# A change to a kernel

A Trainium2 kernel in Tile for eight cores. Each change is traced through the code before it is run; then its result is given, and at the end why.

## The reference

~~~python
import numpy as np
import jax
import jax.numpy as jnp
def _softmax(x, axis=-1):
    return jax.nn.softmax(x, axis=axis)
def _gelu(x):
    return jax.nn.gelu(x, approximate=True)
def _silu(x):
    return jax.nn.silu(x)
def _sigmoid(x):
    return jax.nn.sigmoid(x)
def _layernorm(x, axis=-1, eps=1e-05):
    m = jnp.mean(x, axis=axis, keepdims=True)
    v = jnp.var(x, axis=axis, keepdims=True)
    return (x - m) / jnp.sqrt(v + eps)
def _scatter_add(tgt, idx, src, axis=0):
    return tgt.at[idx].add(src)
def _segment_sum(src, seg, n):
    return jax.ops.segment_sum(src, seg, n)
kernel_name = 'mk_rec_standalone_d1_rec_r8_2b2dd8'
def setup_float32(seed: int=0):
    np.random.seed(seed)
    _w = jnp.asarray
    def _rec_inputs():
        import jax
        import jax.numpy as jnp
        _rk = jax.random.key(0)
        r_features = jax.random.uniform(jax.random.fold_in(_rk, 1), (1024, 2, 5128), jnp.float32, 0.0, 1)
        r_stm = 0.00782532 + 1.00527 * jax.random.normal(jax.random.fold_in(_rk, 2), (1024, 2, 1), jnp.float32)
        return (r_features, r_stm)
    r_features, r_stm = _rec_inputs()
    def _L0_rec_setup():
        import jax, jax.numpy as jnp
        import numpy as np
        B, P, NUM_FEATURES, M = (512, 2, 5128, 512)
        key = jax.random.key(0)
        ks = jax.random.split(key, 8)
        return {'features': jax.random.uniform(ks[0], (B, P, NUM_FEATURES), dtype=jnp.float32), 'stm': jax.random.normal(ks[1], (B, P, 1), dtype=jnp.float32), 'W_ft': jax.random.normal(ks[2], (M, NUM_FEATURES), dtype=jnp.float32) * 0.01, 'b_ft': jax.random.normal(ks[3], (M,), dtype=jnp.float32) * 0.01, 'W1': jax.random.normal(ks[4], (32, 2 * M), dtype=jnp.float32) * 0.05, 'b1': jax.random.normal(ks[5], (32,), dtype=jnp.float32) * 0.05, 'W2': jax.random.normal(ks[6], (1, 32), dtype=jnp.float32) * 0.1, 'b2': jax.random.normal(ks[7], (1,), dtype=jnp.float32) * 0.1}
    _L0_rec_all = _L0_rec_setup()
    _L0_rec_in = {k: v for k, v in _L0_rec_all.items() if k in ('W_ft', 'b_ft', 'W1', 'b1', 'W2', 'b2')}
    del _L0_rec_all
    return {'r_features': r_features, 'r_stm': r_stm, 'L0_rec_W_ft': _L0_rec_in['W_ft'], 'L0_rec_b_ft': _L0_rec_in['b_ft'], 'L0_rec_W1': _L0_rec_in['W1'], 'L0_rec_b1': _L0_rec_in['b1'], 'L0_rec_W2': _L0_rec_in['W2'], 'L0_rec_b2': _L0_rec_in['b2']}
def reference_float32(r_features, r_stm, L0_rec_W_ft, L0_rec_b_ft, L0_rec_W1, L0_rec_b1, L0_rec_W2, L0_rec_b2):
    import jax
    import jax.numpy as jnp
    def _L0_rec_ref(features, stm, W_ft, b_ft, W1, b1, W2, b2):
        import jax, jax.numpy as jnp
        import numpy as np
        B, P, NUM_FEATURES, M = (512, 2, 5128, 512)
        w = jnp.einsum('bpf,mf->bpm', features, W_ft) + b_ft
        accumulator = stm * w
        l1_x = jnp.clip(accumulator, 0.0, 1.0).reshape(features.shape[0], -1)
        l2_x = jnp.clip(l1_x @ W1.T + b1, 0.0, 1.0)
        return l2_x @ W2.T + b2
    y = _L0_rec_ref(r_features, r_stm, L0_rec_W_ft, L0_rec_b_ft, L0_rec_W1, L0_rec_b1, L0_rec_W2, L0_rec_b2)
    return y
_drawn_inputs = setup_float32
def setup_float32(seed=0):
    import zlib
    import numpy as np
    out = dict(_drawn_inputs(seed))
    spreads = {}
    factors = {'L0_rec_b_ft': 2.797}
    for name, (base, spread) in spreads.items():
        noise = np.random.default_rng([zlib.crc32(name.encode()), seed]).standard_normal(out[name].shape)
        drawn = base * np.exp(spread * noise) if base else spread * noise
        out[name] = jnp.asarray(drawn.astype(out[name].dtype))
    for name, factor in factors.items():
        out[name] = (out[name] * factor).astype(out[name].dtype)
    return out
def setup_inputs():
    return {k: jnp.asarray(v).astype(jnp.bfloat16) for k, v in setup_float32(0).items()}
def reference(**inputs):
    out = reference_float32(**{k: v.astype(jnp.float32) for k, v in inputs.items()})
    return jax.tree.map(lambda v: v.astype(jnp.bfloat16), out)
~~~

## The kernel

This version passes the check below.

~~~python
import contextlib
from concourse import bass, mybir
from concourse.replica_groups import get_hbm_peer
ALU = mybir.AluOpType
AF = mybir.ActivationFunctionType
BF = mybir.dt.bfloat16
F32 = mybir.dt.float32
ET = mybir.EngineType
HALF = 256
K = 2564
KS = 256
KREM = 4
BLK = 64
KN = KS + KREM
KQ = (K - KN) // 4
CHUNKS = (4, 5)
WPARTS = ((0, 1), (1, 1), (2, 1), (3, 1)), ((0, 2), (2, 2))
def input_shard_spec():
    pair = ("core_a", "core_b")
    return {"r_features": (pair, None, "hbm"), "r_stm": (pair, None, None), "L0_rec_W_ft": (None, "hbm")}
def kernel(tc, ins, outs):
    nc = tc.nc
    F = ins["r_features"][:, :, :].rearrange("b p k -> (b p) k")
    W = ins["L0_rec_W_ft"]
    Wg = W[:, :].rearrange("(g r) k -> r g k", r=32)
    W1 = ins["L0_rec_W1"]
    with tc.sbuf_pool(name="sb", bufs=1) as sb, tc.psum_pool(name="ps", bufs=1) as ps:
        accs = [ps.tile([128, 2, HALF], F32, name=f"accs{h}") for h in range(2)]
        acck = [ps.tile([128, HALF], F32, name=f"acck{m}") for m in range(4)]
        tps = [ps.tile([128, HALF], F32, name=f"tps{i}") for i in range(2)]
        cols = [slice(0, 192), slice(192, 256)]
        last_k = [acck[3][:, 0:192], tps[1][:, 0:64]]
        warm = sb.tile([128, 512], BF, name="warm")
        ident = sb.tile([128, 128], BF, name="ident")
        wn = sb.tile([128, 4, KN], BF, name="wn")
        fn = sb.tile([128, 4, KN], BF, name="fn")
        wnr = sb.tile([128, 2, 2, 2, 32], BF, name="wnr")
        fnr = sb.tile([128, 2, 128], BF, name="fnr")
        wnT = [[sb.tile([128, 256], BF, name=f"wnT{h}_{k}") for k in range(2)] for h in range(2)]
        fnT = [sb.tile([128, 2, 256], BF, name=f"fnT{k}") for k in range(2)]
        XF, XW, TF, TW = [], [], [], []
        for c, nb in enumerate(CHUNKS):
            spans = [(b, min(2, nb - b)) for b in range(0, nb, 2)]
            XF.append([sb.tile([128, 8, nb * BLK], BF, name=f"xf{c}_{h}") for h in range(2)])
            XW.append({(m, t): sb.tile([128, 4 * t, nb * BLK], BF, name=f"xw{c}_{m}") for m, t in WPARTS[c]})
            TF.append([[(b, n, sb.tile([128, n, 256, 2], BF, name=f"tf{c}_{h}_{b}"))
                        for b, n in (((0, 1), (1, 1), (2, 2)) if (c, h) == (0, 1) else spans)] for h in range(2)])
            TW.append([[(b, n, sb.tile([128, n, 128, 2], BF, name=f"tw{c}_{m}_{b}")) for b, n in (spans if c == 0 and m < 3 or m == 0 else [(0, nb)])] for m in range(4)])
        bias = sb.tile([128, 4], BF, name="bias")
        biasf = sb.tile([128, 4], F32, name="biasf")
        trf = sb.tile([128, 256], BF, name="trf")
        trw = sb.tile([128, 256], BF, name="trw")
        TS = [sb.tile([128, n, 256, 2], BF, name=f"ts{b}") for b, n, _ in TF[1][1]]
        x1 = sb.tile([128, 8, 32], BF, name="x1")
        t1 = sb.tile([128, 8, 32], BF, name="t1")
        stmb = sb.tile([128, HALF], BF, name="stmb")
        b1r = sb.tile([1, 32], BF, name="b1r")
        ones = sb.tile([1, 128], BF, name="ones")
        scr = sb.tile([1, 128], BF, name="scr")
        w2b = sb.tile([128, 33], BF, name="w2b")
        send = sb.tile([128, 4, HALF], BF, name="send")
        recvs = [sb.tile([128, HALF], BF, name=f"recvs{i}") for i in range(2)]
        recv = sb.tile([128, 4, HALF], BF, name="recv")
        z = [sb.tile([128, HALF], F32, name=f"z{m}") for m in range(4)]
        u = [send[:, 0, :]] + [sb.tile([128, HALF], BF, name=f"u{m}")[:] for m in range(1, 4)]
        l1x = [sb.tile([128, HALF], BF, name=f"l1x{m}") for m in range(4)]
        l2 = sb.tile([128, 33], BF, name="l2")
        prod = sb.tile([128, 33], BF, name="prod")
        col = sb.tile([128, 32], BF, name="col")
        mine = sb.tile([128, 32], BF, name="mine")
        every = sb.tile([4, 8, 32], BF, name="every")
        l1ps = tps[0][:, 0:32]
        order = {ET.PE, ET.DVE, ET.SP, ET.Activation}
        with (
            contextlib.ExitStack() as stack,
            nc.allow_non_contiguous_dma(reason="small parameter loads"),
        ):
            stack.enter_context(tc.manual_schedule(engines=order))
            nc.vector.memset(warm[:], 0.0)
            nc.gpsimd.memset(ident[:], 1.0)
            nc.gpsimd.affine_select(out=ident[:], in_=ident[:], compare_op=ALU.is_equal, fill=0.0, base=0,
                                    pattern=[[-1, 128]], channel_multiplier=1)
            nc.vector.memset(fnr[:], 0.0)
            nc.vector.memset(wnr[:], 0.0)
            def load_w(eng, c, part, c0, n, qs=range(4)):
                m, t = part
                for q in qs:
                    s = KN + KQ * q + c0
                    eng.dma_start(out=XW[c][part][32 * q:32 * q + 32, :, :], in_=Wg[:, 4 * m:4 * (m + t), s:s + n])
            def load_f(c, h, c0, n):
                src = F[bass.ds(offs[h], HALF), :].rearrange("(g r) k -> r g k", r=32)
                for q in range(4):
                    s = KN + KQ * q + c0
                    nc.sync.dma_start(out=XF[c][h][32 * q:32 * q + 32, :, :], in_=src[:, :, s:s + n])
            def natural(x):
                return x[:, 0:KN].rearrange("(t p) k -> p t k", p=128)
            for t in range(2):
                nc.scalar.dma_start(out=fn[:, 2 * t:2 * t + 2, 0:KN], in_=natural(F[256 * t:256 * t + 256, :]))
            for eng, t in ((nc.gpsimd, 0), (nc.scalar, 2)):
                eng.dma_start(out=wn[:, t:t + 2, 0:KN], in_=natural(W[128 * t:128 * t + 256, :]))
            vpar = nc.vector.snap(nc.vector.partition_id() % 2)
            slots = [nc.vector.snap(256 - vpar * 256), nc.vector.snap(vpar * 256)]
            gslots = [nc.vector.snap(64 - vpar * 64), nc.vector.snap(vpar * 64)]
            n = CHUNKS[0] * BLK
            par = nc.sync.snap(nc.sync.partition_id() % 2)
            offs = [nc.sync.snap(HALF - par * HALF), nc.sync.snap(par * HALF)]
            load_w(nc.scalar, 0, (0, 1), 0, n, (2, 3))
            nc.scalar.copy(scr[:], ident[0:1, :])
            for part in WPARTS[0]:
                load_w(nc.gpsimd, 0, part, 0, n, (0, 1))
                if part[0] == 0:
                    for t, x in ((ones, 1.0), (l2, 1.0), (col, 0.0)):
                        nc.gpsimd.memset(t[:], x)
            nc.gpsimd.dma_start(out=bias[:], in_=ins["L0_rec_b_ft"][:].rearrange("(m p) -> p m", p=128))
            load_f(0, 0, 0, n)
            for part in WPARTS[0][1:]:
                load_w(nc.sync, 0, part, 0, n, (2, 3))
            load_f(0, 1, 0, n)
            c0, n = n, CHUNKS[1] * BLK
            load_f(1, 0, c0, n)
            stm = ins["r_stm"][:, :, :].rearrange("b p o -> o (b p)")
            for part in WPARTS[1]:
                load_w(nc.sync, 1, part, c0, n)
                if part[0] == 0:
                    nc.sync.dma_start(out=stmb[:], in_=stm[:, bass.ds(offs[1], HALF)].to_broadcast([128, HALF]))
            load_f(1, 1, c0, n)
            nc.sync.dma_start(out=b1r[:], in_=ins["L0_rec_b1"][:].unsqueeze(0))
            nc.sync.dma_start(out=w2b[:, 0:32], in_=ins["L0_rec_W2"][:, :].to_broadcast([128, 32]))
            nc.sync.dma_start(out=w2b[:, 32:33], in_=ins["L0_rec_b2"][:].unsqueeze(1).to_broadcast([128, 1]))
            started = [set(), set()]
            def mm_s(m, lhsT, rhs):
                h = m // 2
                nc.tensor.matmul(accs[h][:, m % 2, :], lhsT=lhsT, rhs=rhs, start=not started[0] & {h}, stop=False, skip_group_check=True)
                started[0].add(h)
            def mm_k(m, lhsT, rhs, last=False):
                if m == 3:
                    for acc, c in zip(last_k, cols):
                        nc.tensor.matmul(acc, lhsT=lhsT, rhs=rhs[:, c], start=m not in started[1], stop=last, skip_group_check=True)
                    started[1].add(m)
                    return
                nc.tensor.matmul(acck[m][:], lhsT=lhsT, rhs=rhs, start=m not in started[1], stop=last, skip_group_check=True)
                started[1].add(m)
            def flip_pe(banks, src, h, dsts):
                for kt in range(2):
                    off = 256 * kt if len(banks) == 1 else 0
                    out = banks[kt % len(banks)].bitcast(BF)[:, off:off + 256]
                    for t in range(2):
                        nc.tensor.transpose(out[:, 128 * t:128 * t + 128], src[:, 2 * h + t, 128 * kt:128 * kt + 128], ident[:])
                    if len(banks) == 2:
                        nc.vector.tensor_copy(dsts[kt], out)
                if len(banks) == 1:
                    for kt in range(2):
                        nc.vector.tensor_copy(dsts[kt], banks[0].bitcast(BF)[:, 256 * kt:256 * kt + 256])
            def flip_w(banks, h):
                flip_pe(banks, wn, h, [t[:] for t in wnT[h]])
            def flip_f(banks, h):
                flip_pe(banks, fn, h, [t[:].rearrange("p s r -> p (s r)")[:, bass.ds(slots[h], 256)] for t in fnT])
            def flip_rem(bank, src, t):
                nc.tensor.transpose(bank.bitcast(BF)[:, 128 * t:128 * t + 128],
                                    src[:, t], ident[:])
            def spread_f(h):
                nc.vector.tensor_copy(fnr[:, :, bass.ds(gslots[h], 64)].rearrange("p i (g k) -> p i g k", g=2)[:, :, :, 0:KREM],
                                      fn[:, 2 * h:2 * h + 2, KS:KN].unsqueeze(2).to_broadcast([128, 2, 2, KREM]))
            def idle(n):
                for i in range(n):
                    nc.tensor.matmul(acck[3][:], lhsT=warm[:, 0:128], rhs=warm[:, 0:256], start=True, stop=True)
            def flip(dst, src, b, n):
                s = src[:, :, b * BLK:(b + n) * BLK].bitcast(F32).rearrange("p g (b r) -> p b g r", b=n)
                d = dst[:].rearrange("p b n two -> p b (n two)").bitcast(F32).rearrange("p b (g r) -> p b g r", r=32)
                nc.vector.transpose(d, s)
            def mm_nat(mm, h, m):
                for kt in range(2):
                    mm(m, wnT[m // 2][kt][:, 128 * (m % 2):128 * (m % 2) + 128], fnT[kt][:, h, :])
            def flips_w(c, m, spans=slice(None)):
                (first, t), = [p for p in WPARTS[c] if p[0] <= m < p[0] + p[1]]
                flips(TW[c][m][spans], XW[c][first, t][:, 4 * (m - first):4 * (m - first) + 4, :])
            def flips(dst, src):
                for b, n, t in dst:
                    flip(t, src, b, n)
            for h in range(2):
                nc.vector.memset(fnT[0][0:1].rearrange("p s r -> p (s r)")[:, bass.ds(slots[h], 2)], 0.0)
            idle(9)
            for h in range(2):
                spread_f(h)
            flip_f([t[:] for t in acck[0:2]], 0)
            flip_f([t[:] for t in acck[2:4]], 1)
            for i in range(2):
                nc.scalar.copy(wnr[:, i, :, :, 0:KREM], wn[:, i:4:2, KS:KN].unsqueeze(1).to_broadcast([128, 2, 2, KREM]))
            flip_w([t[:] for t in tps], 0)
            flip_w([accs[1][:].rearrange("p a b -> p (a b)")], 1)
            for m in range(2):
                mm_nat(mm_k, 1, m)
            for i in range(2):
                flip_rem(tps[0][:, 0:128], wnr[:].rearrange("p i f g k -> p i (f g k)"), i)
            for i in range(2):
                flip_rem(tps[0][:, 128:256], fnr, i)
            nc.scalar.copy(trw[:], tps[0][:].bitcast(BF)[:, 0:256])
            nc.scalar.copy(trf[:], tps[0][:].bitcast(BF)[:, 256:512])
            for m in range(2, 4):
                mm_nat(mm_k, 1, m)
            for m in range(4):
                mm_nat(mm_s, 0, m)
            def block(tiles, b):
                return next(t[:, b - b0] for b0, n, t in tiles if b0 <= b < b0 + n)
            def bulk(mm, c, h, ms, end=False, scaled=False, blocks=None):
                for m in ms:
                    for b in blocks or range(CHUNKS[c]):
                        tf = TS[b // 2][:, b % 2] if scaled else block(TF[c][h], b)
                        tw = block(TW[c][m], b)
                        for e in range(2):
                            kw = {"last": True} if end and (b + 1, e) == (CHUNKS[c], 1) else {}
                            mm(m, tw[:, :, e], tf[:, :, e], **kw)
            def rem(mm, m, q):
                lo, hi = 32 * q, 32 * q + KREM
                mm(m, trw[lo:hi, 128 * (m % 2):128 * (m % 2) + 128], trf[lo:hi, :])
            flips_w(0, 0)
            flips(TF[0][0], XF[0][0])
            for m in range(1, 4):
                flips_w(0, m)
            flips(TF[0][1], XF[0][1])
            for i in range(2):
                rem(mm_s, i, 0)
                rem(mm_s, 2 + i, 1)
                rem(mm_k, i, 2)
                rem(mm_k, 2 + i, 3)
            bulk(mm_s, 0, 0, range(4))
            for b in range(CHUNKS[0]):
                bulk(mm_k, 0, 1, range(4), blocks=(b,))
            flips(TF[1][0], XF[1][0])
            nc.vector.memset(every[:, 0, 0:2], 0.0)
            cc = stack.enter_context(tc.collective(replica_groups=[list(range(8))], shared_outs=[recv[:], every[:]], sems=2))
            got, done = cc.sems
            nc.gpsimd.tensor_copy(x1[:, 0, 0:2], TF[1][0][0][2][:, 0, 0, :])
            for q in range(4):
                nc.gpsimd.dma_start(out=x1[32 * q:32 * q + 32, :, :], in_=W1[:, :].rearrange("j (t f) -> j t f", t=8)[:, :, 32 * q:32 * q + 32])
            for m in range(2):
                flips_w(1, m)
            nc.scalar.copy(biasf[:], bias[:])
            nc.vector.scalar_tensor_tensor(acck[2][:], acck[2][:], biasf[:, 2:3], stmb[:], op0=ALU.add, op1=ALU.mult)
            flips_w(1, 2)
            for acc, c in zip(last_k, cols):
                nc.vector.scalar_tensor_tensor(acc, acc, biasf[:, 3:4], stmb[:, c], op0=ALU.add, op1=ALU.mult)
            flips_w(1, 3)
            nc.vector.transpose(t1[:].rearrange("p t j -> p (t j)"), x1[:].rearrange("p t j -> p (t j)"))
            flips(TF[1][1], XF[1][1])
            for (b, n, tf), ts in zip(TF[1][1], TS):
                eng = nc.vector if n == 2 else nc.gpsimd
                eng.tensor_tensor(ts[:], tf[:], stmb[:].unsqueeze(1).unsqueeze(3).to_broadcast([128, n, 256, 2]), op=ALU.mult)
            for h in range(2):
                bulk(mm_s, 1, 0, (2 * h, 2 * h + 1))
                nc.scalar.copy(send[:, 2 * h:2 * h + 2, :], accs[h][:, :, :])
            for arm in tc.SwitchCoreId([ET.Pool], n=128):
                peer = get_hbm_peer(arm.pa)
                cc.remote_dma(recv[:], send[:], remote_sem=got, pid=peer.peer_pid, routing_id=peer.peer_routing_id,
                              dma_engine_mask=peer.peer_dma_mask)
            def l1mm(m, last=False):
                for p in range(2):
                    nc.tensor.matmul(l1ps, lhsT=l1x[m][:].rearrange("f (b p) -> f p b", p=2)[:, p, :], rhs=t1[:, 4 * p + m, :],
                                     start=False, stop=last and p == 1)
            def clip(out, x):
                nc.vector.tensor_scalar(out, x, 0.0, 1.0, op0=ALU.max, op1=ALU.min)
            for m in (1, 0, 2):
                bulk(mm_k, 1, 1, (m,), end=True, scaled=m > 1)
                if m == 1:
                    cc.wait_inc(got, 16, acquire=[recv[:]], expected_ns=5000)
                    for i in (1, 0):
                        nc.gpsimd.tensor_tensor(recvs[i][:], recv[:, 2 + i, :], stmb[:], op=ALU.mult)
                    for acc, c in zip(last_k, cols):
                        nc.vector.tensor_tensor(acc, acc, recvs[1][:, c], op=ALU.add)
                if m < 2:
                    nc.vector.scalar_tensor_tensor(z[m][:], acck[m][:], biasf[:, m:m + 1], recv[:, m, :], op0=ALU.add, op1=ALU.add)
            nc.gpsimd.tensor_tensor(u[0], z[0][:], stmb[:], op=ALU.mult)
            nc.vector.tensor_tensor(u[1], z[1][:], stmb[:], op=ALU.mult)
            nc.vector.tensor_tensor(u[2], acck[2][:], recvs[0][:], op=ALU.add)
            clip(l1x[1][:], u[1])
            clip(l1x[2][:], u[2])
            clip(l1x[0][:], u[0])
            for i, (acc, c) in enumerate(zip(last_k, cols)):
                for b in range(CHUNKS[1]):
                    tw = block(TW[1][3], b)
                    for e in range(2):
                        nc.tensor.matmul(acc, lhsT=tw[:, :, e], rhs=TS[b // 2][:, b % 2, c, e], start=False,
                                         stop=(b + 1, e) == (CHUNKS[1], 1), skip_group_check=True)
                clip(l1x[3][:, c], acc)
            nc.tensor.matmul(l1ps, lhsT=ones[:], rhs=b1r[:], start=True, stop=False)
            for m in (1, 2, 0, 3):
                l1mm(m, last=m == 3)
            nc.vector.tensor_scalar(l2[:, 0:32], l1ps, 0.0, 1.0, op0=ALU.max, op1=ALU.min)
            nc.vector.scalar_tensor_tensor(prod[:], l2[:], 1.0, w2b[:], op0=ALU.mult, op1=ALU.mult, accum_out=col[:, 0:1])
            nc.vector.transpose(mine[:], col[:])
            rows = mine[:].rearrange("(q r) f -> q r f", r=32)[:, 0]
            cc.remote_dma_broadcast_einops(every[:], rows, remote_sem=done, repeat="R p f -> S p R f")
            cc.wait_inc(done, 16, acquire=[every[:]])
        nc.sync.dma_start(out=outs[0][:, :].flatten().rearrange("(r q f) -> q r f", r=8, q=4), in_=every[:])
~~~

## The check

Each version is built for the chip and then run in the instruction-level simulator with its race detector on. The run must end, and the outputs must be finite and agree with the reference within bounds. A version can fail by a data race, a semaphore race, a deadlock, NaN or inf, wrong values, a read of memory that it has not written, or a refusal by the build. The simulator fills memory that was never written with NaN and refuses most reads of bytes that still belong to an earlier tile. Tile gives a tile its slot at its first write; tiles of one tag take their slots in the order in which the code first writes them, while other ready work may be reordered; a deadlock over slots is found when the kernel is built.

## Change 1, to the kernel above

~~~diff
--- before.py
+++ after.py
@@ -106,17 +106,12 @@
             offs = [nc.sync.snap(HALF - par * HALF), nc.sync.snap(par * HALF)]
             load_w(nc.scalar, 0, (0, 1), 0, n, (2, 3))
             nc.scalar.copy(scr[:], ident[0:1, :])
-            for part in WPARTS[0]:
-                load_w(nc.gpsimd, 0, part, 0, n, (0, 1))
-                if part[0] == 0:
-                    for t, x in ((ones, 1.0), (l2, 1.0), (col, 0.0)):
-                        nc.gpsimd.memset(t[:], x)
-            nc.gpsimd.dma_start(out=bias[:], in_=ins["L0_rec_b_ft"][:].rearrange("(m p) -> p m", p=128))
+            load_w(nc.gpsimd, 0, WPARTS[0][0], 0, n, (0, 1))
             load_f(0, 0, 0, n)
             for part in WPARTS[0][1:]:
                 load_w(nc.sync, 0, part, 0, n, (2, 3))
             load_f(0, 1, 0, n)
-            c0, n = n, CHUNKS[1] * BLK
+            c0, n_a, n = n, n, CHUNKS[1] * BLK
             load_f(1, 0, c0, n)
             stm = ins["r_stm"][:, :, :].rearrange("b p o -> o (b p)")
             for part in WPARTS[1]:
@@ -183,6 +178,12 @@
             for h in range(2):
                 spread_f(h)
             flip_f([t[:] for t in acck[0:2]], 0)
+            nc.gpsimd.tensor_copy(XW[0][1, 1][:, 0, 0:2], fnr[:, 0, 0:2])
+            for t, x in ((ones, 1.0), (l2, 1.0), (col, 0.0)):
+                nc.gpsimd.memset(t[:], x)
+            for part in WPARTS[0][1:]:
+                load_w(nc.gpsimd, 0, part, 0, n_a, (0, 1))
+            nc.gpsimd.dma_start(out=bias[:], in_=ins["L0_rec_b_ft"][:].rearrange("(m p) -> p m", p=128))
             flip_f([t[:] for t in acck[2:4]], 1)
             for i in range(2):
                 nc.scalar.copy(wnr[:, i, :, :, 0:KREM], wn[:, i:4:2, KS:KN].unsqueeze(1).to_broadcast([128, 2, 2, KREM]))
~~~

### Trace

1. The diff, hunk by hunk.
 - Hunk 1, Pool loads: the loop over `WPARTS[0]` becomes one load, `load_w(nc.gpsimd, 0, WPARTS[0][0], 0, n, (0, 1))`. The loads of parts (1,1), (2,1), (3,1), the memsets of `ones`, `l2`, `col` and the load of `bias` leave this place.
 - Hunk 1, names: `c0, n_a, n = n, n, CHUNKS[1] * BLK` adds `n_a`.
 - Hunk 2: after `flip_f(..., 0)`, Pool gets a new `tensor_copy` into `XW[0][1, 1][:, 0, 0:2]` from `fnr[:, 0, 0:2]`. The three memsets, the loads of parts 1 to 3 for q = 0, 1 with width `n_a`, and the `bias` load follow it.
 - No PSUM tile, semaphore, pool tag or tile shape changes.

2. Names. Before the tuple assignment n = 4 * 64 = 256. The right side is evaluated first, so c0 = 256, n_a = 256, n = 320. The chunk 1 loads still use c0 = 256 and n = 320. The moved `load_w(nc.gpsimd, 0, part, 0, n_a, (0, 1))` has width 256, and `XW[0][1,1]` is `[128, 4, 256]`. For q = 0 the source starts at 260, for q = 1 at 260 + 576 = 836. These match the original addresses, so the widths close.

3. Which bytes of the chunk 0 weight tiles does each load cover? `load_w` writes `XW[c][part][32 * q:32 * q + 32, :, :]`.
 - Part (0,1): Pool writes partitions 0 to 63 (q = 0, 1), the scalar queue 64 to 127 (q = 2, 3). Unchanged.
 - Part (1,1): `load_w(nc.sync, 0, part, 0, n, (2, 3))` writes partitions 64 to 127; the moved Pool load writes 0 to 63.
 - Parts (2,1) and (3,1): the same split, and no new writer.
 Every partition of every part still gets its data from some load. The first read of part 1 is `flips_w(0, 1)`, traced after both.

4. The moved small tiles. `ones` is first read by the bias matmul near the end, `l2` and `col` near the last vector instructions, and `bias` by `nc.scalar.copy(biasf[:], bias[:])` after the collective opens. The new place precedes all of these, so each read has its writer traced before it.

5. Is the new copy legal on Pool? Source and destination are SBUF bf16 tiles, `[128, 2]` each, and neither is PSUM, which Pool may not touch. `fnr` was cleared by `nc.vector.memset(fnr[:], 0.0)` and filled by `spread_f(0)` and `spread_f(1)`, both traced earlier, so no unwritten byte is read. The two register-held slots in `spread_f` are 0 and 64 in either order, so both halves are filled. Legality and initialisation close.

6. Can the new wait form a cycle? The copy needs `spread_f`, which needs the `fn` loads on the scalar queue, and it needs the sync load of part (1,1). Neither of those needs a later Pool instruction. The affine select for `ident` and the Pool load of `wn` are ahead of it. `flip_f(..., 0)` on PE needs `ident` and `fn` only. No cycle.

7. What does the copy overwrite? Its destination is `XW[0][1, 1][:, 0, 0:2]`: all 128 partitions, group g = 0, first two columns. The later Pool loads replace partitions 0 to 63, q = 0 and 1. For partitions 64 to 127 the question is whether the sync load lands after the copy. In the code, `for part in WPARTS[0][1:]: load_w(nc.sync, 0, part, 0, n, (2, 3))` is traced well before the copy. Tile records the write-after-write dependency in traced order, so the copy waits for that DMA and lands on top of it.

8. Does anything restore those bytes? The remaining writers of `XW[0][1, 1]` are `load_w(nc.gpsimd, 0, part, 0, n_a, (0, 1))` with `part = (1, 1)`, which stop at partition 63. `load_w(nc.sync, 1, part, ...)` writes `XW[1]`, other tiles. So partitions 64 to 127 keep two `fnr` elements each when `flips_w(0, 1)` transposes the tile. By contrast the existing `nc.gpsimd.tensor_copy(x1[:, 0, 0:2], ...)` is followed by four loads, q = 0 to 3, that cover all of `x1`. That form is harmless and this one is not.

9. What do the stale values stand for? Partition 32q + r, group 0 of part m = 1, holds `W` row 128 + r. With q = 2 and 3 and two columns, four of the core's 2564 columns are wrong for rows 128 to 159. `fnr[:, 0, 0:2]` is slot 0, group 0, k = 0 and 1, which `spread_f` filled with features, uniform in 0 to 1. The right values are normal times 0.01.

10. Size of the error. Each wrong column adds about 0.5 * 0.5 = 0.25 to the hidden sum. Four columns per core add about 1, and the HBM peer, holding the other half of the columns, adds about 1 more after `recv` is summed. The true sum has spread about 0.01 * sqrt(5128 / 3) = 0.41. So 32 of the 512 hidden units, for both perspectives, sit about 2 too high before the multiplication by stm and the clip.

11. Does it wash out? For positive stm those units go from a mean near 0.16 to about 0.7. Through `W1` at 0.05 the shift is near 0.05 * sqrt(32) * 0.55, about 0.15 per first-layer unit, against a spread near 0.4. Through `W2` at 0.1 with about half of 32 units unclipped, the output moves by about 0.06. The output itself has a size of a few tenths. The check's bounds are not printed, but this is far above bf16 rounding. All values stay finite.

12. Could it be a race instead? The copy, the sync load, the Pool loads and the transpose all touch a tile that Tile tracks, and Tile generates the semaphores between them. Pool being absent from `order` only frees its schedule; data dependencies stay. No race follows.

13. Weighing. The moved loads, memsets and names close. The one fault is the ordering copy that covers 128 partitions while only 64 are reloaded behind it. Traced order places it after the sync load on every schedule, so rows 128 to 159 of `W` carry features in place of weights. The forecast is a run that ends with finite but wrong outputs.

Verdict before the run: it gives wrong values (chance of passing: 4 in 100).

### Result

The version gave wrong values.

~~~text
AssertionError: relative error 2.621223e-01 > 2e-2
assert 0.2621223271720214 < 0.02
~~~

## Trying a fix

Steps 7 to 9 found this fault: the copy's two columns of features on partitions 64 to 127 give the relative error 2.621223e-01 > 2e-2. The repair confines it to partitions 0 to 63, reloaded behind it. The similar `x1` copy is fully reloaded.

~~~diff
--- before.py
+++ after.py
@@ -179,5 +179,5 @@
                 spread_f(h)
             flip_f([t[:] for t in acck[0:2]], 0)
-            nc.gpsimd.tensor_copy(XW[0][1, 1][:, 0, 0:2], fnr[:, 0, 0:2])
+            nc.gpsimd.tensor_copy(XW[0][1, 1][0:64, 0, 0:2], fnr[0:64, 0, 0:2])
             for t, x in ((ones, 1.0), (l2, 1.0), (col, 0.0)):
                 nc.gpsimd.memset(t[:], x)
~~~

The narrowed copy touches only bytes that the q = 0 and q = 1 loads of part (1, 1) rewrite before `flips_w(0, 1)`, and the sync loads of q = 2 and 3 stay intact. Both operands start at partition 0 and `fnr` is written there. No count or space changes, and the first run ended without a race or deadlock. The remaining risk is a second numerical fault hidden by the first, but the moved widths, memsets and bias load all close. Chance of passing: 96 in 100.

The patched version passed the check.

The pass confirms that narrowing the copy cures the fault: every byte that it writes is reloaded behind it. It adds no order and keeps the whole change; the copy merely no longer touches bytes of the sync load. The moved memsets and `bias` load ran only together with the rest, so none is proven alone, and the patched version was not run on a chip. No other printed place needs mending.

## Why change 1 failed

Tile orders overlapping writes to one tile as the code writes them, so the last traced writer decides the bytes. Every byte of a placeholder write that is read afterwards must therefore be replaced by a later write before that read. Before the change no placeholder touched this tile, and its upper half had the sync loads as its only writers. A chip following these dependencies would compute the same wrong result.

The trace in hindsight. The forecast was right, and steps 7 and 8 decided it. Step 10's "The true sum has spread about 0.01 * sqrt(5128 / 3) = 0.41" holds: sqrt(5128 / 3) is 41.3, and the bias that it leaves out, of spread 0.01 * 2.797, about 0.03, keeps the total near 0.41. Step 11's means of 0.16 and 0.7 are loose, since averaging over the positive values of stm gives about 0.13 and 0.8, which only enlarges the shift. Its output shift of 0.06 was a rough estimate made without the bound. The patched version, differing only in the partition range, supports steps 2 to 6 and 12 for the moved loads.

To carry over. When a dummy write is added to a tile to hold back later loads, check that every partition and column it touches is rewritten before it is read, especially where another queue has already filled part of the tile.
